# A change to a kernel

A Trainium2 kernel in raw Bass. Each change is traced through the code before it is run; then its result is given, and at the end why.

## The inputs

The reference program's inputs, by name, type and shape:

~~~text
x: float32 [8, 256, 512]
ctx_2048: float32 [8, 256, 512]
L0_xattn_Wq: float32 [512, 512]
L0_xattn_Wk: float32 [128, 512]
L0_xattn_Wv: float32 [128, 512]
L0_xattn_Wfc: float32 [512, 512]
L0_xattn_bfc: float32 [512]
L0_ffn_gate_weight: float32 [8, 512]
L0_ffn_gate_w: float32 [8, 352, 512]
L0_ffn_up_w: float32 [8, 352, 512]
L0_ffn_down_w: float32 [8, 512, 352]
L0_ffn_sh_gate_w: float32 [704, 512]
L0_ffn_sh_up_w: float32 [704, 512]
L0_ffn_sh_down_w: float32 [512, 704]
~~~

## The kernel

This version passes the check below. Parts that the changes do not touch are left out, as marked.

~~~python
from contextlib import ExitStack
import concourse.bass as bass
from concourse import mybir
F32 = mybir.dt.float32
BF16 = mybir.dt.bfloat16
I32 = mybir.dt.int32
F16 = mybir.dt.float16
ALU = mybir.AluOpType
ACT = mybir.ActivationFunctionType
AX = mybir.AxisListType
P = 128
D = 512
# ... lines 13 to 28 left out
NF = len(FT)
FP = NF * P
# ... lines 31 to 57 left out
PA, PB, PC = SH * EARLY, SLOTS, SH * (TILES - EARLY)
def build(nc, x, ctxT, wqT, wkvT, wfcT, bfc, gwT, wgu, wdn, out):
    def dram(name, shape, dt=F32):
        return nc.dram_tensor(name, shape, dt, kind="Internal").ap()
    q_parts = dram("q_parts", (2, KD, BLOCKS, P, BT), F16)
    k_parts = dram("k_parts", (2, BLOCKS, P, BT), F16)
# ... lines 64 to 68 left out
    xnT_dram = dram("xnT_dram", (TILES, P, 2 * D), F16)
# ... lines 70 to 74 left out
    with ExitStack() as ctx:
# ... lines 76 to 87 left out
        weights16 = weights[:].bitcast(F16)
# ... lines 89 to 99 left out
        at = 0
        q_st = [words(at + s * q_words, q_words).bitcast(F16).rearrange("p (g h t) -> p g h t", g=MG, h=HH) for s in range(4)]
# ... lines 102 to 108 left out
        at = DN0 + (NE - HELD) * DN_W
        KV_0 = at
        k_st = [words(at + s * k_words, k_words).bitcast(F16).rearrange("p (g t) -> p g t", g=MG) for s in range(4)]
# ... lines 112 to 115 left out
        xnT = [words(at + s * KD * BT, KD * BT).bitcast(F16).rearrange("p (s k t) -> p s k t", s=2, k=KD) for s in range(2)]
# ... lines 117 to 120 left out
        at = P1_0
# ... lines 122 to 126 left out
        wq16 = wq_words.bitcast(F16).rearrange("p (s k n) -> p s k n", s=2, k=KD)
        at += KD * D
        parts = [words(at + s * BT, BT).bitcast(F16).rearrange("p (s t) -> p s t", s=2) for s in range(3)]
# ... lines 130 to 137 left out
        at = P3_0
# ... lines 139 to 147 left out
        rows = sb("rows", [P, 8 * D])
# ... lines 149 to 203 left out
        nm = [rows[0:NM, 4 * D + s * P:4 * D + (s + 1) * P].bitcast(F16)
# ... lines 205 to 209 left out
        ln16 = [zero_row[:].bitcast(F16), ln16_sb[:].bitcast(F16)]
# ... lines 211 to 213 left out
        first_xT = [a.bitcast(F16) for a in a_in[0:2]]
        xT = [x.bitcast(F16) for x in xT]
        late_xT = [x.bitcast(F16) for x in tok_in]
# ... lines 217 to 220 left out
        h_sb = [sb(f"h{i}", [P, FP]) for i in range(2)]
        h16 = [h[:].bitcast(F16).rearrange("p (s f) -> p s f", s=2) for h in h_sb]
        silu_out = [h[:].rearrange("p (s f) -> p s f", s=2)[:, :, 0:F // 2] for h in h_sb]
        def two_parts(bank_):
            return bank_[:, 0:F].rearrange("p (s f) -> p s f", s=2)
        hT = [sb(f"hT{i}", [P, 2, NF, P], F16) for i in range(2)]
        route = sb("route", [P, 3, TILES, NE])
        logits, score, pos = route[:, 0], route[:, 1], route[:, 2]
        ident16 = tri[:].bitcast(F16)[:, 0:P]
# ... lines 230 to 246 left out
        lane_iota, tok_id = spare[:, 0:P // 2].bitcast(F16), spare[:, P // 2:P // 2 + TILES]
# ... lines 248 to 252 left out
        lane_hot = rows[:, 4 * D:8 * D].bitcast(F16).rearrange("p (n l) -> p n l", l=P)
        block_tok = [a.bitcast(F16)[:, 0:TILES * SLOTS].rearrange("p (t m) -> p t m", m=SLOTS)
# ... lines 255 to 262 left out
        y_factor, h_high, h_cut = sem("y_factor"), sem("h_high"), sem("h_cut")
        hT_ld = [sem(f"hT_ld{s}") for s in range(2)]
# ... lines 265 to 314 left out
        dn_done, y_evac = sem("dn_done"), sem("y_evac")
# ... lines 316 to 323 left out
        B0, C0 = PA, PA + PB
        GU_BANKS = [(0, 1), (2, 3)]
        Y_BANKS = [4, 5]
        last_hT = [bank[6 + a].bitcast(F16)[:, 0:FP].rearrange("p (j t) -> p j t", j=NF) for a in range(2)]
        XT_BANK, FIRST_ROWS = 7, 4
        TOTAL = PA + PB + PC
# ... lines 330 to 333 left out
        def shared_inv(c):
            return w_inv[:, NE + c:NE + c + 1]
        block = ctx.enter_context(nc.Block())
        @block.sync
        def _(sp):
# ... lines 339 to 498 left out
            def h_rows(w):
                s = w % 2
                sp.wait_ge(h_cut, w + 1)
                if w >= 2:
                    sp.wait_ge(dn_done, w - 1)
                sp.dma_start(hT[s][:].rearrange("p a j t -> p (a j) t"), h_sb[s][:].bitcast(F16),
                             transpose=True).then_inc(hT_ld[s], 16)
            store_lnT(TILES - 2, 0)
            h_rows(0)
# ... lines 508 to 513 left out
                sp.dma_start(xT[s], tile_of(xnT_dram, t)).then_inc(sx_ld[s], 16)
            def load_res_x2(t, s):
                sp.dma_start(tok_in[s], tile_of(x2_dram, t)).then_inc(x2_ld[s], 16)
            def store_base(t, s):
                sp.wait_ge(y_evac, 2 * t + 2)
                sp.dma_start(tile_of(x2_dram, t), tok_in[s]).then_inc(base_st[s], 16)
            for t in range(2):
                load_shared(t + 2, t)
            for w in range(B0):
                t, c = w // 2, w % 2
                if c == 1 and 2 <= t < EARLY - 2:
                    sp.wait_ge(u_ready, w + 1)
                    load_shared(t + 2, t % 2)
                if w >= 4 and c == 0:
                    store_base(t - 2, t % 2)
                if w > 0:
                    h_rows(w)
                if w == 1:
                    for s in range(2):
                        load_res_x2(s, s)
                    sp.wait_ge(dn_cut, SH)
                if w == 2:
                    sp.wait_ge(gu_cut, CUTS - HELD)
                    sp.wait_ge(gu_cut_v, HELD)
                    sp.wait_ge(fc_ready, TILES)
                    sp.wait_ge(xb_done, TILES)
                if w == 6:
                    sp.wait_ge(u_ready, 4)
                if 1 <= w < 8:
                    load_down(w - 1)
                if w == 2 * (EARLY - 3) + 1:
                    sp.wait_ge(table_ready, 1)
                    load_down(NE - 1)
                if w >= 5 and c == 1 and t < EARLY:
                    sp.wait_ge(base_st[t % 2], 16 * ((t - 2) // 2 + 1))
                    load_res_x2(t, t % 2)
            def load_late(m, s):
                sp.dma_start(late_xT[s], tile_of(xnT_dram, m + EARLY)).then_inc(lx_ld[s], 16)
            def store_slots(n, s):
                sp.wait_ge(y_evac, B0 + 1 + n)
                sp.dma_start(tile_of(slot_y_tiles, n), mid[s]).then_inc(y_st[s], 16)
            def load_res(t, q):
                sp.dma_start(res_out[q], tile_of(x2_dram, t)).then_inc(cx2_ld[q % 4], 16)
            def store_out(t, done, q):
                sp.wait_ge(out_done, done + 1)
                sp.dma_start(tile_of(out_tiles, t), gather_2[q]).then_inc(out_st[q % 4], 16)
            def slot_rows(m, s):
                sp.wait_ge(xt_ready, m + 1)
                sp.wait_ge(u_ready, B0 + m - 1)
                sp.dma_start(xT[s].rearrange("p (k t) -> p k t", t=P), x16[s], transpose=True).then_inc(sx_ld[s], 16)
            for w in range(B0, C0):
                if w == B0:
                    store_base(EARLY - 2, 0)
                h_rows(w)
                if w == B0 + 1:
                    store_base(EARLY - 1, 1)
                if w >= B0 + 2:
                    store_slots(w - B0 - 2, w % 2)
                m = w - B0 + 3
                if FIRST_ROWS <= m < SLOTS:
                    slot_rows(m, m % 2)
                if m == SLOTS + 1:
                    for s in range(2):
                        sp.wait_ge(sx_ld[s], SX_SEEN + 16 * len(range(FIRST_ROWS + s, SLOTS, 2)))
                        load_late(s, s)
            def store_pair(m, side):
                store_out(m + side * EARLY, late_done(m) if side else early_done(m), 2 * m + side)
            def load_pair(m, side):
                if m < EARLY:
                    load_res(m + side * EARLY, 2 * m + side)
            for w in range(C0, TOTAL):
                m, c = (w - C0) // 2, (w - C0) % 2
                if c == 0 and m >= 2:
                    store_pair(m - 2, 1)
                    if m < EARLY - 1:
                        load_pair(m, 1)
                if c == 1 and m + 2 < EARLY:
                    sp.wait_ge(u_ready, w + 1)
                    load_late(m + 2, m % 2)
                if c == 1 and 1 <= m < EARLY - 1:
# ... lines 594 to 601 stand in the diff
                    store_pair(2, 0)
                    load_pair(4, 0)
                if m == 0:
                    store_slots(w - B0 - 2, w % 2)
                    if c == 1:
                        for first in range(2):
                            for side in range(2):
                                load_pair(first, side)
            store_pair(EARLY - 1, 0)
            store_pair(EARLY - 2, 1)
            sp.wait_ge(y_evac, TOTAL)
            sp.dma_start(tile_of(out_tiles, TILES - 1), gather_2[TILES - 1]).then_inc(out_st[3], 16)
            for q in range(4):
                sp.wait_ge(out_st[q], OUT_SEEN[q] + 16 * EARLY // 2)
        @block.gpsimd
        def _(pool):
            def select(out_, pattern, op, base_, mult_):
                nc.gpsimd.affine_select(out=out_, in_=out_, compare_op=op, fill=0.0, base=base_,
                                        pattern=pattern, channel_multiplier=mult_).then_inc(pstep, 1)
            for s in range(2):
                nc.gpsimd.memset(h_sb[s][:], 0.0)
            nc.gpsimd.memset(zero_row[:], 0.0).then_inc(consts, 1)
            nc.gpsimd.memset(ident[:], 1.0)
            nc.gpsimd.memset(tri[:], 1.0)
            nc.gpsimd.memset(lower[:], 1.0)
            nc.gpsimd.memset(ones[:], 1.0).then_inc(pstep, 1)
            pool.wait_ge(pstep, 1)
            select(ident[:], [[-1, P]], ALU.is_equal, 0, 1)
            select(tri[:], [[1, P]], ALU.is_gt, 0, -1)
            select(lower[:], [[1, NE // 2], [-1, NE // 2]], ALU.is_gt, 0, 0)
            nc.gpsimd.iota(iota_f[:], [[1, SLOTS + 1]], base=0, channel_multiplier=0,
                           allow_small_or_imprecise_dtypes=True).then_inc(pstep, 1)
            pool.wait_ge(pstep, 5)
            nc.gpsimd.engine_nop().then_inc(consts, 1)
            for n in range(BLOCKS):
                nc.gpsimd.memset(v_res[n], 0.0).then_inc(v_ones, 1)
                pool.wait_ge(v_ones, 2 * n + 1)
                nc.gpsimd.memset(v_res[n][:, :, :, HD:HD + 1], 1.0).then_inc(v_ones, 1)
            pool.wait_ge(v_ones, 2 * BLOCKS)
            pool.wait_ge(ln_done, 2 * TPB)
            for s in range(4):
                for side in range(SIDES):
                    nc.gpsimd.memset(k_st[s][SIDE * side + SIDE // 2:SIDE * (side + 1)], ONE).then_inc(kones, 1)
            pool.wait_ge(kones, 4 * SIDES)
            for n in range(2, BLOCKS):
                pool.wait_ge(ln_scales, n - 1)
                for a in range(TPB):
                    nc.gpsimd.tensor_scalar(x_in[n % 3][:, a, :], x_in[n % 3][:, a, :], mvs[n % 2][:, a, 0:1],
                                            rstds[n % 2][:, a:a + 1], ALU.subtract, ALU.mult).then_inc(ln_pool, 1)
            cut_order = list(range(2 * HELD, CUTS)) + list(range(2 * HELD))
            def load_cut(c):
                h = cut_order[c]
                nc.gpsimd.dma_start(stage_p2[c % 2], wgu[h // 2, :, h % 2 * HALF:(h % 2 + 1) * HALF]).then_inc(gu_ld[c % 2], 16)
            def load_held(h):
                nc.gpsimd.dma_start(stage_p3[h % 3], wgu[h // 2, :, h % 2 * HALF:(h % 2 + 1) * HALF]).then_inc(gu_ld[h % 3], 16)
            def scaled_weights(c):
                return stage_p2[c % 2] if c < CUTS_P2 else stage_p3[(c - CUTS_P2) % 3], w_scale[:, cut_order[c] // 2:cut_order[c] // 2 + 1]
            def scale_weights(c):
                stage, scale = scaled_weights(c)
                pool.wait_ge(gu_first, c + 1)
                nc.gpsimd.tensor_tensor(stage, stage, scale.broadcast_to([P, HALF]), ALU.mult).then_inc(gu_scaled, 1)
            def pool_cuts(c):
                return c + 1 if c < CUTS_P2 else CUTS_P2 + (c - CUTS_P2) // 2 + 1
            def second_part(c):
                stage, _ = scaled_weights(c)
                high, low = cut_place(cut_order[c])
                pool.wait_ge(gu_scaled, pool_cuts(c))
                nc.gpsimd.tensor_tensor(low, stage, high, ALU.subtract).then_inc(gu_cut, 1)
                pool.wait_ge(gu_cut, pool_cuts(c))
            def cut_weights(c):
                stage, scale = scaled_weights(c)
                high, _ = cut_place(cut_order[c])
                pool.wait_ge(gu_ld[c % 2], 16 * (c // 2 + 1))
                nc.gpsimd.tensor_tensor(high, stage, scale.broadcast_to([P, HALF]), ALU.mult).then_inc(gu_first, 1)
                scale_weights(c)
                second_part(c)
                if c + 2 < CUTS_P2:
                    load_cut(c + 2)
            pool.wait_ge(kq_ready, KQ * BLOCKS)
            pool.wait_ge(scale_done, 1)
# ... lines 682 to 747 left out
            for q in range(2 * EARLY):
# ... lines 749 to 751 left out
                elif q > 0:
                    pool.wait_ge(u_ready, C0 + 2 + q)
# ... lines 754 to 758 left out
        def _(act):
# ... lines 760 to 882 left out
                nc.scalar.activation(cut_place(h)[0], stage_p3[h % 3], ACT.Copy,
                                     scale=w_scale[:, h // 2:h // 2 + 1]).then_inc(gu_first, 1)
            for t in range(2, TILES):
                lnt_out(t - 2, t % 2, t // 2 - 1)
                if t + 1 < TILES:
                    ot_evac(t + 1, (t + 1) % 2)
                std2(t)
                if t >= 3:
                    gate_out(t - 3, (t - 3) % 2)
                if t - 2 < 2 * HELD:
                    first_part(t - 2)
                if t == 2:
                    act.wait_ge(scale_done, 2)
                if 2 * HELD + 2 <= t < 2 * HELD + 2 + SH:
                    e = NE + t - 2 * HELD - 2
                    dn_first(e, [dn_raw(e % 3)])
            def silu(w, par, n, inv):
                act.wait_ge(g_ready, w + 1)
                if not (isinstance(w, int) and w < 2):
                    act.wait_ge(hT_ld[par], n * 16)
                nc.scalar.activation(silu_out[par], two_parts(bank[GU_BANKS[par][0]]), ACT.Silu, scale=inv).then_inc(sil_done, 1)
            def square(w, par):
                act.wait_ge(h_raw, w + 1)
                nc.scalar.activation(bank[GU_BANKS[par][0]][:, 0:F], bank[GU_BANKS[par][1]][:, 0:F], ACT.Square,
                                     accum_out=h_sum[:, par:par + 1]).then_inc(h_square, 1)
            def hidden_high(w, par):
                act.wait_ge(h_factor, w + 1)
                nc.scalar.activation(h16[par][:, 0, 0:F], bank[GU_BANKS[par][1]][:, 0:F], ACT.Copy,
                                     scale=h_scale[:, par:par + 1]).then_inc(h_high, 1)
            def cut_down(e):
                if e == 0:
                    act.wait_ge(dn_ld, 16 * (NE - 3))
                else:
                    act.wait_ge(dn_cut, SH + e)
                if e == 5:
                    act.wait_ge(dn_ld_late, 32)
                if e == NE - 1:
                    act.wait_ge(dn_ld_last, FC_SEEN + 48)
                dn_first(e, [dn_raw(e + 1)] if e < NE - 1 else [zero_row[:], ln16_sb[:], dn_tail[:]])
            def unit(w, par, n, inv, between=None):
                silu(w, par, n, inv)
                if between is not None:
                    between()
                square(w, par)
                hidden_high(w, par)
            gate_out(TILES - 3, 1)
            lnt_out(TILES - 2, 0, TILES // 2 - 1)
            silu(0, 0, 0, shared_inv(0))
            gate_out(TILES - 2, 0)
            square(0, 0)
            hidden_high(0, 0)
            lnt_out(TILES - 1, 1, TILES // 2 - 1)
            silu(1, 1, 0, shared_inv(1))
            gate_out(TILES - 1, 1)
            square(1, 1)
            hidden_high(1, 1)
            act.wait_ge(soft_in, 1 + SOFT_SEEN)
            nc.scalar.activation(score, score, ACT.Exp).then_inc(soft_exp, 1)
            assert TOTAL % 2 == 1 and B0 % 2 == 0 and C0 % 2 == 1
            for w in range(2, B0):
                unit(w, w % 2, w // 2, shared_inv(w % 2), None if w < CUT_W else lambda: cut_down(w - CUT_W))
            def routed_unit(j, par, n):
                unit(j + B0, par, n, inv_now[:, par, 0:1])
            def x_high(m, s, n, seen):
                act.wait_ge(slot_ld[s], n * 16 + 16)
                if seen is not None:
                    act.wait_ge(sx_ld[s], seen)
                nc.scalar.activation(x16[s][:, 0:D], slot_in[s], ACT.Copy, scale=X_SCALE).then_inc(x_cut_high, 1)
            routed_unit(0, 0, B0 // 2)
            for j in range(1, 3):
                routed_unit(j, j % 2, (B0 + j) // 2)
                m = j + 3
                act.wait_ge(base_st[m % 2], 16 * EARLY // 2)
                x_high(m, m % 2, m // 2, None)
            with act.Fori(0, (SLOTS - 7) // 2) as i:
                for r in range(2):
                    routed_unit(i * 2 + (3 + r), 1 - r, i + (B0 // 2 + 1 + r))
                    x_high(i * 2 + (6 + r), r, i + 3, i * 16 + (SX_SEEN + 16))
            m = SLOTS - 1
            routed_unit(m - 3, 1, (B0 + m - 3) // 2)
# ... lines 963 to 971 stand in the diff
        @block.tensor
        def _(pe):
            def project_k(n):
                if n > 0:
                    pe.wait_ge(rest_done, n * KQ + 1)
                    pe.wait_ge(c_ld[n % 2], 16 * ((n + 1) // 2))
                for k in range(KD):
                    if n == 0:
                        pe.wait_ge(c_first[k], 32)
                    mm = nc.tensor.matmul(bank[0], wkv_sb[:, k, 0:P], cxT[n % 2][:, k, :], start=(k == 0), stop=(k == KD - 1))
                mm.then_inc(kq_ready, 1)
            def project_v(n, a):
                for k in range(KD):
                    mm = nc.tensor.matmul(bank[5][:, a * P:(a + 1) * P], cxT[n % 2][:, k, a * P:(a + 1) * P],
                                          wkv_sb[:, k, P:2 * P], start=(k == 0), stop=(k == KD - 1))
                if a == TPB - 1:
                    mm.then_inc(v_ready, 1)
            def project_q(n, m, between=None):
                if n > 0:
                    pe.wait_ge(rest_done, n * KQ + Q_BANKS[n][m] + 1)
                else:
                    pe.wait_ge(wq_low, m + 1)
                if n == BLOCKS - 1 and m == KD - 1:
                    pe.wait_ge(rest_done, (n + 1) * KQ + 2)
                if n == BLOCKS - 1 and Q_BANKS[n][m] == 3:
                    pe.wait_ge(nm_done, 1)
                if Q_BANKS[n][m] == 4:
                    pe.wait_ge(kq_read, n + 2)
                for k in range(KD):
                    for i, (xp, wp) in enumerate(((0, 0), (0, 1), (1, 0))):
                        mm = nc.tensor.matmul(bank[Q_BANKS[n][m]], wq16[:, wp, k, m * P:(m + 1) * P], xnT[n % 2][:, xp, k, :],
                                              start=(k == 0 and i == 0), stop=(k == KD - 1 and i == 2))
                    if k == KD - 1:
                        mm.then_inc(kq_ready, 1)
                    if between is not None and k % 2 == 1:
                        between(k // 2)
            def top_transpose(c, at):
                nc.tensor.transpose(at[0:1, 0:P], kq_max[:, c:c + 1], ident[:]).then_inc(kq_t, 1)
            def top_back(i, at):
                pe.wait_ge(kq_row_done, i + 1)
                nc.tensor.transpose(at[:, P:P + 1], kq_row[i % 2], ident[0:1, 0:1]).then_inc(kq_tt, 1)
            def max_fill(v, s, j, qt, banks=(0, 2)):
                two = banks[0] != banks[1]
                if not (isinstance(v, int) and v == 0 and j == 0 and qt == 0):
                    pe.wait_ge(max_done, v * (2 * UG) + (2 * j + qt - (1 if two else 0)))
                g, b = j // UB, j % UB
                for side in reversed(range(SIDES)):
                    for h in range(HH):
                        lo, hi = SIDE * side, SIDE * side + STACK
                        mm = nc.tensor.matmul(bank[banks[qt] + side][:, h * SEQ:(h + 1) * SEQ],
                                              q_st[s][lo:hi, g, h, b * SEQ + qt * P:b * SEQ + (qt + 1) * P],
                                              k_st[s][lo:hi, g, b * SEQ:(b + 1) * SEQ], start=True, stop=True,
                                              tile_position=(lo, 0))
                mm.then_inc(max_ready, 1)
            def unit_ready(v, s, n):
                pe.wait_ge(st_ld[s], (n + 1) * (16 * 2 * SIDES * len(PARTS_Q)))
            def max_transpose(v, par, to):
                pe.wait_ge(max_done, v * (2 * UG) + 2 * UG)
                nc.tensor.transpose(bank[to][0:NM, MXT:MXT + P], mx[par], ident[:]).then_inc(mxt_ready, 1)
            def x_transpose(n, a):
                if n < 2:
                    pe.wait_ge(ln_done, n * TPB + a + 1)
                else:
                    pe.wait_ge(ln_pool, (n - 2) * TPB + a + 1)
                if n > 0 and a >= 2:
                    pe.wait_ge(rest_done, n * KQ + a)
                for k in range(KD):
                    tr = nc.tensor.transpose(bank[XT_BANKS[a]][:, k * P:(k + 1) * P],
                                             x_in[n % 3][:, a, k * P:(k + 1) * P], ident[:])
                tr.then_inc(xT_ready, 1)
            for n in range(BLOCKS):
                last = n == BLOCKS - 1
                project_k(n)
                if n == 0:
                    for a in range(TPB):
                        x_transpose(0, a)
                    project_v(0, 0)
                    pe.wait_ge(consts, 2)
                    pe.wait_ge(wq_square, 1)
                    top_transpose(WQ, bank[3])
# ... lines 1052 to 1216 left out
            with pe.Fori(1, BLOCKS - 1) as i:
# ... lines 1218 to 1228 left out
            def gate_up(w, par, x_T, gu):
                if not (isinstance(w, int) and w < 2):
                    pe.wait_ge(h_cut, w - 1)
# ... lines 1232 to 1238 left out
            def down(w, par, n, dn):
                pe.wait_ge(hT_ld[par], n * 16 + 16)
                if not (isinstance(w, int) and w < 2):
                    pe.wait_ge(y_evac, w - 1)
                for j in range(NF):
                    for n, (hp, wp) in enumerate(((0, 0), (0, 1), (1, 0))):
                        mm = nc.tensor.matmul(bank[Y_BANKS[par]][:], hT[par][:, hp, j, :], dn(wp, j),
                                              start=(j == 0 and n == 0), stop=(j == NF - 1 and n == 2))
                mm.then_inc(dn_done, 1)
# ... lines 1248 to 1338 left out
            with pe.Fori(0, (SLOTS - 5) // 2) as i:
# ... lines 1340 to 1345 left out
            def late_up(m, s, n, c):
                if c == 0:
                    pe.wait_ge(lx_ld[s], n * 16 + (16 + LX_SEEN[s]))
                gate_up(m * 2 + (C0 + c), (C0 + c) % 2, late_xT[s], shared_gu(c))
            def late_down(m, c):
                down(m * 2 + (C0 + c), (C0 + c) % 2, m + (C0 + c) // 2, shared_dn(c))
# ... lines 1352 to 1359 left out
            with pe.Fori(1, (TILES - EARLY) // 2) as i:
# ... lines 1361 to 1367 left out
            pe.wait_ge(h_cut, TOTAL)
# ... lines 1369 to 1372 left out
            pe.wait_ge(h_high, TOTAL + 1)
            pe.wait_ge(h_cut, TOTAL + 1)
            pe.wait_ge(y_evac, TOTAL - 2)
            for j in range(NF):
                for n, (hp, wp) in enumerate(((0, 0), (0, 1), (1, 0))):
                    mm = nc.tensor.matmul(bank[Y_BANKS[0]][:], hT[0][:, hp, j, :], shared_dn(1)(wp, j),
                                          start=(j == 0 and n == 0), stop=(j == NF - 1 and n == 2))
            mm.then_inc(dn_done, 1)
        @block.vector
        def _(dve):
# ... lines 1383 to 1649 left out
            def hidden_low(w, par):
                dve.wait_ge(h_high, w + 1)
                nc.vector.scalar_tensor_tensor(h16[par][:, 1, 0:F], bank[GU_BANKS[par][1]][:, 0:F], h_scale[:, par:par + 1],
                                               h16[par][:, 0, 0:F], ALU.mult, ALU.subtract).then_inc(h_cut, 1)
# ... lines 1654 to 1658 left out
            def add_down(w, par, col, to):
                dve.wait_ge(dn_done, w + 1)
# ... lines 1661 to 1808 left out
            def early_hidden(w):
                hidden(w, w % 2, shared_inv(w % 2))
# ... lines 1811 to 1889 left out
            def slot_result(m, s, n):
                dve.wait_ge(dn_done, m + (B0 + 1))
# ... lines 1892 to 1929 left out
            with dve.Fori(0, (SLOTS - 7) // 2) as i:
# ... lines 1931 to 1955 left out
            def late_sum(m, c):
# ... lines 1957 to 1959 left out
                else:
                    dve.wait_ge(y_evac, m * 2 + (C0 + 1))
                add_down(m * 2 + (C0 + c), (C0 + c) % 2, (C0 + c) % 2, res_out[q])
            def late_out(m):
                q, n, t = 2 * m + 1, m // 2, m + EARLY
                dve.wait_ge(y_evac, m * 2 + (C0 + 2))
# ... lines 1966 to 1971 left out
            def late_unit(m, c):
                hidden(m * 2 + (C0 + c), (C0 + c) % 2, shared_inv(c))
                hidden_factor(m * 2 + (C0 + c), (C0 + c) % 2)
            def late_low(m, c):
                hidden_low(m * 2 + (C0 + c), (C0 + c) % 2)
            def late_factor(m, c):
                par = (C0 + c) % 2
                down_factor(m * 2 + (C0 + c), par, shared_dn_inv(c), par, m * 2 + (C0 + c - 1))
# ... lines 1980 to 1998 left out
            for m in range(2, EARLY):
# ... lines 2000 to 2006 left out
                if m == last:
                    early_out(last, 0)
                    hidden(m * 2 + (C0 + 1), (C0 + 1) % 2, shared_inv(1))
                    early_out(last, 1)
                    hidden_factor(m * 2 + (C0 + 1), (C0 + 1) % 2)
# ... lines 2012 to 2019 left out
            nc.vector.tensor_copy(hT[0][:, 1, :, :], last_hT[1]).then_inc(h_cut, 1)
# ... lines 2021 to 2028 left out
            for c in range(2):
                if c == 1:
                    dve.wait_ge(y_evac, TOTAL - 1)
                add_down(TOTAL - 2 + c, (C0 + c) % 2, (C0 + c) % 2, gather_2[q])
# ... lines 2033 to 2070 left out
~~~

## The check

Each version is built for the chip and then run in the instruction-level simulator with its race detector on. The run must end, and the outputs must be finite and agree with the reference within bounds. A version can fail by a data race, a semaphore race, a deadlock, NaN or inf, wrong values, a read of memory that it has not written, or a refusal by the build. The simulator fills memory that was never written with NaN and refuses most reads of bytes that still belong to an earlier tile.

## Change 1, to the kernel above

~~~diff
--- before.py
+++ after.py
@@ -594,8 +594,6 @@
                     side_m = m - 1 if m < 3 else m
                     store_pair(side_m, 0)
                     load_pair(side_m + 2, 0)
-                if w < TOTAL - 1:
-                    h_rows(w)
                 if c == 0 and m == EARLY - 1:
                     load_pair(m, 1)
                 if c == 0 and m == 3:
@@ -963,9 +961,17 @@
             x_high(m, 0, m // 2, SX_SEEN + 16 * ((m - FIRST_ROWS) // 2))
             for j in range(SLOTS - 3, SLOTS):
                 routed_unit(j, j % 2, (B0 + j) // 2)
-            with act.Fori(C0 // 2, (TOTAL - 1) // 2) as i:
-                for par in range(2):
-                    unit(i * 2 + (par + 1), 1 - par, i + par, shared_inv(par))
+            def late_rows(w, s):
+                act.wait_ge(h_cut, w + 1)
+                if w == C0:
+                    act.wait_ge(hT_ld[0], 16 * (C0 // 2 + 1))
+                act.wait_ge(dn_done, w - 1)
+                act.dma_start(hT[s][:].rearrange("p a j t -> p (a j) t"), h_sb[s][:].bitcast(F16),
+                              transpose=True).then_inc(hT_ld[s], 16)
+            for w in range(C0, TOTAL):
+                unit(w, w % 2, w // 2, shared_inv((w - C0) % 2))
+                if w < TOTAL - 1:
+                    late_rows(w, w % 2)
             act.wait_ge(dn_done, TOTAL - 2)
             act.wait_ge(xt_ready, SLOTS + 1)
             nc.scalar.copy(hT[0][:, 0, :, :], last_hT[0]).then_inc(h_high, 1)
~~~

### Trace

1. The diff in order.
 - Hunk 1 removes `if w < TOTAL - 1: h_rows(w)` from the SP loop over `range(C0, TOTAL)`. It touches the SP queue, `hT`, `h_sb`, `hT_ld`, and SP's waits on `h_cut` and `dn_done`.
 - Hunk 2a replaces the ACT `Fori` of late units by a Python loop calling `unit(w, w % 2, w // 2, shared_inv((w - C0) % 2))`.
 - Hunk 2b adds `late_rows(w, s)` on ACT. It waits on `h_cut`, on `hT_ld[0]` once, and on `dn_done`, then issues a transposing DMA `h_sb[s]` to `hT[s]` that increments `hT_ld[s]` by 16.

2. Unit arguments. The assert makes C0 and TOTAL odd; write C0 = 2k+1.
 - Old first trip, i = k: w = 2k+1 with parity 1, n = k, `shared_inv(0)`. Then w = 2k+2 with parity 0, n = k+1, `shared_inv(1)`.
 - New: w = 2k+1 gives parity 1, n = k, inverse 0. w = 2k+2 gives parity 0, n = k+1, inverse 1.
 - Old last trip, i = (TOTAL-1)/2 - 1, ends at w = TOTAL-1, as the new loop does.
 - `silu` skips its wait only for integer w < 2, and here w is larger. The unrolling changes no value.

3. Is the new DMA legal on ACT? The Trainium skill's DMA page gives plain transposes to the hardware descriptor path, issued from SP or ACT, with a 2-byte dtype and an SBUF destination. The operands are F16 views in SBUF, word for word those of `h_rows`.

4. Can an SP transpose be in flight beside an ACT transpose? The same page warns that two transposing streams corrupt each other unless the later one waits for the earlier one's full count.
 - SP's last `h_rows` is w = C0-1 = 2k, side 0. Side 0 has carried w = 0, 2, ..., 2k, which is k+1 DMAs, so the full count is 16(k+1). `act.wait_ge(hT_ld[0], 16 * (C0 // 2 + 1))` asks exactly that before the first ACT transpose.
 - Side 1 has carried 1, 3, ..., 2k-1, which is k DMAs. `silu(C0, 1, k, ...)` waits for `hT_ld[1]` at 16k. Both are full.
 - `slot_rows` also transposes. At m == SLOTS+1, which is w = C0-2, SP waits for both `sx_ld` totals, before it issues `h_rows(C0-1)`. ACT's wait on that DMA carries the order on.
 - SP issues no printed transpose after C0. Closed for the printed lines.

5. Can increments from two queues on `hT_ld[s]` meet one wait wrongly?
 - Side 1: ACT's first increment, at w = 2k+1, follows its own wait for 16k. Side 0: its first, at w = 2k+2, follows the wait for 16(k+1).
 - Middle trip, w and w+2 on one side: `silu(w+2)` waits for 16·((w+2)//2). For odd w+2 that is every odd unit through w; for even w+2 it is every even unit through w. So the w increment is complete before the w+2 DMA issues.
 - `down(w)` waits n·16+16, with n = m + (C0+c)//2 in `late_down`: c = 0 gives k+m for w = 2k+1+2m, and c = 1 gives k+1+m. These match. Each value has one possible source.

6. Source and destination hazards of the DMA.
 - Source: `h16[par][:, 0]` is written by ACT in `hidden_high`, and `[:, 1]` by DVE in `hidden_low`, which waits `h_high` and then increments `h_cut`. `act.wait_ge(h_cut, w + 1)` therefore covers both halves, ACT's own write included. Queue order on ACT is not needed.
 - The next overwrite of `h_sb[s]` is `silu(w+2)`, behind `hT_ld[s]` as in step 5. DVE writes there only after `h_high`, downstream of that silu.
 - Destination: the last reader of `hT[s]` is `down(w-2)`. Its completion makes `dn_done` w-1, which is the new wait.
 - End: w = TOTAL-1 has no `late_rows`. The ACT copy into `hT[0]` waits `dn_done` TOTAL-2, so `down(TOTAL-3)` has consumed the last side 0 DMA.

7. Does ACT waiting in line create a cycle? ACT now holds `silu(w+1)` until `h_cut` w+1 and `dn_done` w-1.
 - `h_cut` w+1 needs `hidden_low(w)`, fed by `hidden_high(w)`, already issued by ACT.
 - `dn_done` w-1 needs `down(w-2)`. That needs the `hT_ld` of w-2, issued two trips earlier, and `y_evac` at w-3, meaning units through w-4. Those need hT loads issued earlier still.
 - `gate_up(w+1)` waits only for `h_cut` w, so PE does not need a later ACT unit to reach those downs.
 - First trip, w = C0: `down(C0-2)`, fed by SP. Last, w = TOTAL-2: `down(TOTAL-4)`.
 - A cycle would follow if DVE waited for silu or square of w+1 before `hidden_low(w)`. DVE's late loop order is left out; the printed helpers show no such dependence. This remains the open risk.

8. Which SP accesses lost an order through the removed waits?
 - `load_late(m+2, m%2)` has its own `u_ready` w+1, so the readers of that buffer are done.
 - `store_slots` has its own `y_evac`. `store_pair` waits `out_done`, and `load_pair(side_m+2, 0)` and `load_pair(m, 1)` follow the store of the pair two earlier, so reuse of `cx2_ld[q % 4]` still follows the consumer of the preceding load.
 - `load_pair(EARLY-1, 1)` follows `store_pair(EARLY-3, 1)` in the same trip.
 - The first four loads, at w = C0+1, follow `store_slots(SLOTS-1, ...)`, which waits `y_evac` B0+SLOTS = C0. Every routed unit has been summed by then, a stronger fact about downs than the removed `dn_done` C0. Only `h_cut` C0+2 is lost.
 - Does `res_out` overlay something that only that wait guarded? Its layout is left out; the routed buffers are covered by `y_evac`, and nothing printed shows late-unit data there.
 - Early tiles 0 and 1 of `x2_dram` were confirmed by SP's own `base_st` waits in the earlier loop.

9. Does removing SP work stall SP differently? SP drops two waits per trip and gains none, so stores and loads can only run earlier, still behind `out_done`, `u_ready` and `y_evac`.

10. Weighing. No certain fault appears. The riskiest access is the first ACT transpose beside SP's stream; it closes on `act.wait_ge(hT_ld[0], 16 * (C0 // 2 + 1))` together with the `hT_ld[1]` wait in `silu`. Residual doubt sits in the unseen DVE order (a deadlock) and the unseen overlay of `res_out` (a race). The forecast is that this version passes.

Verdict before the run: it passes the check (chance of passing: 79 in 100).

### Result

The version passed the check. It also gave the right result on a Trainium2 chip.

## Why change 1 passed

A near version failed with a data race:

~~~text
RaceCondition: Serialization hazard (transpose DMA then transpose DMA): the earlier instruction completes at semaphore $118 >= 448 and engine Activation has only waited for $118 >= 432 when the current instruction issues; two descriptor streams (different issuing engines or SWDGE queues) may have crossbar transposes in flight at the same time. On trn2 both complete with status ok while whole source rows can land in the wrong columns of both destinations. Make that engine wait for the value the earlier instruction completes at, its full completion count: a smaller count, or waiting only until the earlier instruction has issued, is not enough.
Earlier instruction:
[cut]
~~~

From that version to this one:

~~~diff
--- before.py
+++ after.py
@@ -964,4 +964,6 @@
             def late_rows(w, s):
                 act.wait_ge(h_cut, w + 1)
+                if w == C0:
+                    act.wait_ge(hT_ld[0], 16 * (C0 // 2 + 1))
                 act.wait_ge(dn_done, w - 1)
                 act.dma_start(hT[s][:].rearrange("p a j t -> p (a j) t"), h_sb[s][:].bitcast(F16),
~~~

The weak point is the hand-over of the hidden-layer transposes from SP to ACT. SP still issues `h_rows(C0-1)` into `hT[0]`; ACT issues the next transpose at w = C0.

The rule, given by both the message and the Trainium skill's DMA page, is that two transposing streams need the later one to wait for the earlier one's full completion count.

None of ACT's other waits gives that. `silu(C0-1)` waits for the side 0 count before that DMA, `silu(C0)` waits on `hT_ld[1]`, and `dn_done` at C0-1 covers `down(C0-2)`, one unit short of the consumer of the SP load. The added `act.wait_ge(hT_ld[0], 16 * (C0 // 2 + 1))` closes the gap.

The near version lacks only that wait and the `if` above it. Its message shows 448 needed and 432 waited for: 16·28 and 16·27. That fits side 0 with C0 // 2 = 27. The instruction names are cut, so the likely pair is `h_rows(C0-1)` on SP and `late_rows(C0, 1)` on ACT.

Before the change, SP issued both. Later ACT transposes share one stream. The near version's behaviour on a chip: not run.

The trace in hindsight. Step 4 decided it: it found the two issuing queues, counted 16(k+1) on side 0 and 16k on side 1, and matched the added wait to the full count. With k = 27 the side 0 count is 448, as in the message. The message's 432 is the earlier side 0 count on the same semaphore, which `silu(C0-1)` waits for; the side 1 count of 16k only happens to equal it. 

Step 7 rested on DVE's left-out late order and step 8 on the left-out layout of `res_out`. For this build the simulator pass settles both as checks, showing no deadlock and no detected race there. The chip run gave the right result.

To carry over. When transposing DMAs move from one issuing engine to another, check that the new engine, before its first transpose, has waited for the full count of the old engine's last one on every semaphore it used, or for a later signal whose issuer had already waited for that count, as SP had for `sx_ld` here; a consumer count one unit short does not cover it.
